# Expert phase: weight loads split by chunk and interleaved with pair loads; TensorE step rotated so the next tile's expert lookup and weight wait come earlier

A Trainium2 kernel in raw Bass, reviewed for correctness before it was run.

## The reference

~~~python
import numpy as np
import jax
import jax.numpy as jnp
def _softmax(x, axis=-1):
    return jax.nn.softmax(x, axis=axis)
def _gelu(x):
    return jax.nn.gelu(x, approximate=True)
def _silu(x):
    return jax.nn.silu(x)
def _sigmoid(x):
    return jax.nn.sigmoid(x)
def _layernorm(x, axis=-1, eps=1e-05):
    m = jnp.mean(x, axis=axis, keepdims=True)
    v = jnp.var(x, axis=axis, keepdims=True)
    return (x - m) / jnp.sqrt(v + eps)
def _scatter_add(tgt, idx, src, axis=0):
    return tgt.at[idx].add(src)
def _segment_sum(src, seg, n):
    return jax.ops.segment_sum(src, seg, n)
kernel_name = 'mk_xattn_ffn_d1_seqx_r2_f3125f'
def setup_inputs(seed: int=0):
    np.random.seed(seed)
    _w = jnp.asarray
    def _rec_inputs():
        import jax
        import jax.numpy as jnp
        _rk = jax.random.key(seed)
        x = -0.0005207 + 1.001 * jax.random.normal(jax.random.fold_in(_rk, 1), (8, 512, 512), jnp.float32)
        _lenS = 512 - jax.random.randint(jax.random.fold_in(_rk, 7), (8,), 0, max(1, 512 // 4) + 1, jnp.int32)
        _lenS2 = 512 - jax.random.randint(jax.random.fold_in(_rk, 8), (8,), 0, max(1, 512 // 4) + 1, jnp.int32)
        _ctx_1024P = jax.random.normal(jax.random.fold_in(_rk, 11), (8, 16, 512), jnp.float32)
        _ctx_1024c = jax.random.dirichlet(jax.random.fold_in(_rk, 511), 0.3 * jnp.ones((16,), jnp.float32), (8, 512))
        _ctx_1024t = jnp.einsum('bsk,bkd->bsd', _ctx_1024c, _ctx_1024P)
        _ctx_1024t = _ctx_1024t * jax.lax.rsqrt(jnp.mean(jnp.square(_ctx_1024t)) + 1e-12) * 0.953939
        ctx_1024 = -0.000514642 + 1.00011 * (_ctx_1024t + 0.3 * jax.random.normal(jax.random.fold_in(_rk, 611), (8, 512, 512), jnp.float32))
        _validS = jnp.arange(512)[None, :] < _lenS[:, None]
        _validS2 = jnp.arange(512)[None, :] < _lenS2[:, None]
        _causal = jnp.tril(jnp.ones((512, 512), dtype=bool))
        mask_1x1xSxS2_ik0 = jnp.where(jnp.broadcast_to(_validS2[0:1, None, None, :], (1, 1, 512, 512)), 0, 1).astype(jnp.int32)
        return (x, ctx_1024, mask_1x1xSxS2_ik0)
    x, ctx_1024, mask_1x1xSxS2_ik0 = _rec_inputs()
    def _L0_xattn_setup():
        import jax, jax.numpy as jnp
        import numpy as np
        import math
        D = 512
        H = 16
        KVH = 2
        DK = D // H
        REP = H // KVH
        def _rope(x, pos):
            dk = x.shape[-1]
            inv_freq = 1.0 / 10000.0 ** (jnp.arange(0, dk, 2, dtype=jnp.float32) / dk)
            freqs = pos.astype(jnp.float32)[:, None] * inv_freq[None, :]
            cos = jnp.cos(freqs)
            sin = jnp.sin(freqs)
            x1, x2 = jnp.split(x, 2, axis=-1)
            return jnp.concatenate([x1 * cos - x2 * sin, x2 * cos + x1 * sin], axis=-1)
        key = jax.random.key(seed)
        ks = jax.random.split(key, 7)
        B, L = (1, 1024)
        q = jax.random.normal(ks[0], (B, L, D), jnp.float32)
        k = jax.random.normal(ks[1], (B, L, D), jnp.float32)
        v = jax.random.normal(ks[2], (B, L, D), jnp.float32)
        mask = jnp.tril(jnp.ones((L, L), jnp.int32))[None, None]
        s = 1.0 / math.sqrt(D)
        wq = jax.random.normal(ks[3], (D, D), jnp.float32) * s
        wk = jax.random.normal(ks[4], (D, D // REP), jnp.float32) * s
        wv = jax.random.normal(ks[5], (D, D // REP), jnp.float32) * s
        wo = jax.random.normal(ks[6], (D, D), jnp.float32) * s
        return {'query': q, 'key': k, 'value': v, 'mask': mask, 'wq': wq, 'wk': wk, 'wv': wv, 'wo': wo}
    _L0_xattn_all = _L0_xattn_setup()
    _L0_xattn_in = {k: v for k, v in _L0_xattn_all.items() if k in ('wq', 'wk', 'wv', 'wo')}
    del _L0_xattn_all
    def _L0_ffn_setup():
        import jax, jax.numpy as jnp
        import numpy as np
        B, S, D = (2, 512, 512)
        E, K, F, FS = (8, 2, 256, 512)
        key = jax.random.key(seed)
        ks = jax.random.split(key, 9)
        s = lambda k, shape, fan: jax.random.normal(k, shape, jnp.float32) * fan ** (-0.5)
        return {'x': jax.random.normal(ks[0], (B, S, D), jnp.float32), 'Wr': s(ks[1], (D, E), D), 'Wg': s(ks[2], (E, D, F), D), 'Wu': s(ks[3], (E, D, F), D), 'Wd': s(ks[4], (E, F, D), F), 'Sg': s(ks[5], (D, FS), D), 'Su': s(ks[6], (D, FS), D), 'Sd': s(ks[7], (FS, D), FS), 'expert_bias': jnp.zeros((E,), jnp.float32)}
    _L0_ffn_all = _L0_ffn_setup()
    _L0_ffn_in = {k: v for k, v in _L0_ffn_all.items() if k in ('Wr', 'Wg', 'Wu', 'Wd', 'Sg', 'Su', 'Sd', 'expert_bias')}
    del _L0_ffn_all
    return {'x': x, 'ctx_1024': ctx_1024, 'mask_1x1xSxS2_ik0': mask_1x1xSxS2_ik0, 'L0_xattn_wq': _L0_xattn_in['wq'], 'L0_xattn_wk': _L0_xattn_in['wk'], 'L0_xattn_wv': _L0_xattn_in['wv'], 'L0_xattn_wo': _L0_xattn_in['wo'], 'L0_ffn_Wr': _L0_ffn_in['Wr'], 'L0_ffn_Wg': _L0_ffn_in['Wg'], 'L0_ffn_Wu': _L0_ffn_in['Wu'], 'L0_ffn_Wd': _L0_ffn_in['Wd'], 'L0_ffn_Sg': _L0_ffn_in['Sg'], 'L0_ffn_Su': _L0_ffn_in['Su'], 'L0_ffn_Sd': _L0_ffn_in['Sd'], 'L0_ffn_expert_bias': _L0_ffn_in['expert_bias']}
def reference(x, ctx_1024, mask_1x1xSxS2_ik0, L0_xattn_wq, L0_xattn_wk, L0_xattn_wv, L0_xattn_wo, L0_ffn_Wr, L0_ffn_Wg, L0_ffn_Wu, L0_ffn_Wd, L0_ffn_Sg, L0_ffn_Su, L0_ffn_Sd, L0_ffn_expert_bias):
    import jax
    import jax.numpy as jnp
    def _L0_xattn_ref(query, key, value, mask, wq, wk, wv, wo):
        import jax, jax.numpy as jnp
        import numpy as np
        import math
        D = 512
        H = 16
        KVH = 2
        DK = D // H
        REP = H // KVH
        def _rope(x, pos):
            dk = x.shape[-1]
            inv_freq = 1.0 / 10000.0 ** (jnp.arange(0, dk, 2, dtype=jnp.float32) / dk)
            freqs = pos.astype(jnp.float32)[:, None] * inv_freq[None, :]
            cos = jnp.cos(freqs)
            sin = jnp.sin(freqs)
            x1, x2 = jnp.split(x, 2, axis=-1)
            return jnp.concatenate([x1 * cos - x2 * sin, x2 * cos + x1 * sin], axis=-1)
        B, L, _ = query.shape
        Q = (query @ wq).reshape(B, L, H, DK).transpose(0, 2, 1, 3)
        K = (key @ wk).reshape(B, L, KVH, DK).transpose(0, 2, 1, 3)
        V = (value @ wv).reshape(B, L, KVH, DK).transpose(0, 2, 1, 3)
        K = jnp.repeat(K, REP, axis=1)
        V = jnp.repeat(V, REP, axis=1)
        pos = jnp.arange(L)
        Q = _rope(Q, pos)
        K = _rope(K, pos)
        scores = jnp.einsum('bhqd,bhkd->bhqk', Q, K) / math.sqrt(DK)
        scores = jnp.where(mask == 0, -1000000000.0, scores)
        attn = jax.nn.softmax(scores, axis=-1)
        out = jnp.einsum('bhqk,bhkd->bhqd', attn, V)
        out = out.transpose(0, 2, 1, 3).reshape(B, L, H * DK)
        return out @ wo
    def _L0_ffn_ref(x, Wr, Wg, Wu, Wd, Sg, Su, Sd, expert_bias):
        import jax, jax.numpy as jnp
        import numpy as np
        B, S, D = (2, 512, 512)
        E, K, F, FS = (8, 2, 256, 512)
        b, s, d = x.shape
        xf = x.reshape(-1, d)
        T = xf.shape[0]
        logits = xf @ Wr + expert_bias
        top_v, top_i = jax.lax.top_k(logits, K)
        probs = jax.nn.softmax(top_v, axis=-1)
        rw = jnp.zeros_like(logits).at[jnp.arange(T)[:, None], top_i].set(probs)
        gate = jnp.einsum('td,edf->tef', xf, Wg)
        up = jnp.einsum('td,edf->tef', xf, Wu)
        h = jax.nn.silu(gate) * up
        eo = jnp.einsum('tef,efd->ted', h, Wd)
        out = jnp.einsum('te,ted->td', rw, eo)
        out = out + jax.nn.silu(xf @ Sg) * (xf @ Su) @ Sd
        return out.reshape(b, s, d)
    x = x + _L0_xattn_ref(_layernorm(x, axis=-1), ctx_1024, ctx_1024, mask_1x1xSxS2_ik0, L0_xattn_wq, L0_xattn_wk, L0_xattn_wv, L0_xattn_wo)
    x = x + _L0_ffn_ref(_layernorm(x, axis=-1), L0_ffn_Wr, L0_ffn_Wg, L0_ffn_Wu, L0_ffn_Wd, L0_ffn_Sg, L0_ffn_Su, L0_ffn_Sd, L0_ffn_expert_bias)
    return x
_drawn_inputs = setup_inputs
def setup_inputs(seed=0):
    import zlib
    import numpy as np
    out = dict(_drawn_inputs(seed))
    spreads = {'L0_ffn_expert_bias': (0.0, 0.1)}
    factors = {}
    for name, (base, spread) in spreads.items():
        noise = np.random.default_rng([zlib.crc32(name.encode()), seed]).standard_normal(out[name].shape)
        drawn = base * np.exp(spread * noise) if base else spread * noise
        out[name] = jnp.asarray(drawn.astype(out[name].dtype))
    for name, factor in factors.items():
        out[name] = (out[name] * factor).astype(out[name].dtype)
    return out
~~~

## The kernel before

This version passed the check below.

Parts that the change does not touch are left out, as marked.

~~~python
import math
from contextlib import ExitStack
import numpy as np
import concourse.bass as bass
from concourse import mybir
F32, F32R, I32, U32 = mybir.dt.float32, mybir.dt.float32r, mybir.dt.int32, mybir.dt.uint32
ALU = mybir.AluOpType
ACT = mybir.ActivationFunctionType
P = 128
B, L, D = 8, 512, 512
TOKENS = B * L
TILES = TOKENS // P
TT = L // P
DC = D // P
H, KVH, DK = 16, 2, 32
REP = H // KVH
KV = KVH * DK
GH = P // DK
HG = H // GH
RING = GH + 2
E, F, FS = 8, 256, 512
FC = F // P
CW = 2 * F + D // FC
VISITS = TOKENS * 2 // P + E
SLOTS = E * TOKENS + (VISITS + 1) * P
NO_TOKEN = 1 << 20
EPS = 1e-5
MASKED = 2.0 ** 100
HUGE = 3.0e38
def alone(eng, passed):
    eng.sem_inc(passed, 1)
def tables(nc):
# ... lines 33 to 43 left out
    return dict(
# ... lines 45 to 48 left out
        columns=constant("c_columns", np.concatenate([np.arange(P)[:, None], np.tile(np.arange(E), (P, 1))], 1)),
# ... lines 50 to 52 left out
def attention_phase(nc, k, x_rows, ctx_rows, mask, wq, wk, wv, wo, x2_rows):
    with ExitStack() as ctx:
        def sb(name, shape, dt=F32):
            return ctx.enter_context(nc.sbuf_tensor("a_" + name, shape, dt))
# ... lines 57 to 91 left out
        psum = ctx.enter_context(nc.psum_tensor("a_psum", [P, 8, 512], F32))
# ... lines 93 to 99 left out
        s = {n: ctx.enter_context(nc.semaphore("a_" + n)) for n in names.split()}
        x_loaded, ctx_loaded, res_loaded, stored = (
            [ctx.enter_context(nc.semaphore(f"a_{n}{i}")) for i in range(2)] for n in ("x_in", "ctx_in", "x_res", "stored"))
        STATS, XN, XT, Q, KT, WO = ({slot: t for t, slot in enumerate(slots)} for slots in (
            (3, 4, 7, 8), (4, 5, 8, 9), (5, 6, 9, 10), (6, 7, 10, 11), (8, 9, 12, 13), (2, 3, 4, 5)))
        OUT_BANK = 5
# ... lines 106 to 111 left out
        ET, VT = evacuated(H * TT, True), evacuated(H * TT, False)
        def ring(h):
            return h % GH + (GH * (h // GH % 2) if h % GH < 2 else 0)
        def weigh_steps(part, h):
            g = h // GH - 1
            if g == -1:
                return [(g, c) for c in range(TT)] if h == 0 and part != "first" else [None] * TT
            return {0: [None, (g, 0), None, (g, 1)], 1: [None, (g, 2), None, (g, 3)]}.get(h % GH, [None] * TT)
        def scale_slot(part, h):
            if h == 1 and part != "first":
                return -1
            return h // GH - 1 if h % GH == 2 and h > GH else None
        def turns(first, last):
            order = []
# ... lines 126 to 156 left out
        KINDS = {"xT": (TT, 1, "xT_split"), "ctxT": (TT, 1, "ctxT_ready"), "q": (TT, 1, "q_rotated"), "kv": (TT, 1, "kv_read"),
# ... lines 158 to 173 left out
        with nc.Block() as block:
# ... lines 175 to 220 left out
            def _(pool):
# ... lines 222 to 241 left out
                def stack(b, par, h):
                    batch, at = (par, h) if h < H else (1 - par, h - H)
                    twice_q = q[:, batch, :, DK * at:DK * (at + 1)].unsqueeze(2).broadcast_to([P, TT, 2, DK])
                    if h == H:
# ... lines 246 to 363 left out
            def _(pe):
# ... lines 365 to 413 left out
                def scores(part, b, par, h, t):
                    batch, at = (par, h) if h < H else (1 - par, h - H)
                    if t == 0:
                        pe.wait_ge(s["qT_ready"], upto(b, "qT", h))
# ... lines 418 to 421 left out
                def turn_probs(part, b, h, c):
# ... lines 423 to 427 left out
                    if i >= 0 or part != "first":
                        back, i = (0, i) if i >= 0 else (1, i + H * TT)
                        if evacuated_by_act(i // TT, i % TT):
                            pe.wait_ge(s["t_freed_act"], b * ET + (evacuated(i + 1, True) - back * ET))
                        else:
                            pe.wait_ge(s["t_freed_vec"], b * VT + (evacuated(i + 1, False) - back * VT))
                    four(psum[:, t_bank(h, c)], lambda t: probs[:, h % 2, t, P * c:P * (c + 1)], ident).then_inc(s["t_filled"], 1)
                def weighted(b, par, g, c):
                    if c == 0:
                        pe.wait_ge(s["t_freed_act"], b * ET + evacuated(TT * GH * (g + 1), True))
                        pe.wait_ge(s["t_freed_vec"], b * VT + evacuated(TT * GH * (g + 1), False))
                        wait_count(pe, s["att_ready"], upto(b, "spread", g - 1))
                    batch, at = (par, g) if g >= 0 else (1 - par, g + HG)
                    for j in range(GH):
                        h = GH * at + j
# ... lines 443 to 532 left out
            def _(dve):
# ... lines 534 to 552 left out
                def rotate(src, table, t, heads, cos_part, sin_part):
                    halves = src.rearrange("p (h r d) -> p h r d", h=heads, r=2)
                    cos = table[:, t, 0].unsqueeze(1).broadcast_to([P, heads, DK])
                    sin = table[:, t, 1].rearrange("p (r d) -> p r d", r=2)
                    nc.vector.tensor_tensor(cos_part[:].rearrange("p (h d) -> p h d", h=heads), src.rearrange("p (h d) -> p h d", h=heads), cos, ALU.mult)
                    out = sin_part[:].rearrange("p (h r d) -> p h r d", h=heads, r=2)
                    nc.vector.tensor_tensor(out[:, :, 0], halves[:, :, 1], sin[:, 0].unsqueeze(1).broadcast_to([P, heads, DK // 2]), ALU.mult)
                    return nc.vector.tensor_tensor(out[:, :, 1], halves[:, :, 0], sin[:, 1].unsqueeze(1).broadcast_to([P, heads, DK // 2]), ALU.mult)
                def projected_kv(part, b, par, t):
                    n = upto(b, "kv", t)
# ... lines 563 to 672 left out
def shared_phase(nc, k, x2_rows, xn_rows, out_rows, wr, sg, su, sd, expert_bias, wg, wu, wd, pairs, halves, tile_table):
    with ExitStack() as ctx:
        def sb(name, shape, dt=F32):
            return ctx.enter_context(nc.sbuf_tensor("b_" + name, shape, dt))
        def sem(name):
            return ctx.enter_context(nc.semaphore("b_" + name))
# ... lines 679 to 694 left out
        hT_hi, hT_lo = sb("hT_hi", [P, FS], F32R), sb("hT_lo", [P, FS], F32R)
        w_raw, w_hi, w_lo = sb("w_raw", [P, 2, CW]), sb("w_hi", [P, 2, CW], F32R), sb("w_lo", [P, 2, CW], F32R)
        logits, best, best_at, best_f = sb("logits", [P, E]), sb("best", [P, E]), sb("best_at", [P, E], U32), sb("best_f", [P, 2])
        chosen, picked, counted = sb("chosen", [P, 2, E]), sb("picked", [P, E]), sb("counted", [P, E])
# ... lines 699 to 704 left out
        psum = ctx.enter_context(nc.psum_tensor("b_psum", [P, 8, 512], F32))
        XT, GATE, UP, DOWN, HT, LOGITS, RANK = 0, 1, 2, 3, 5, 6, 7
# ... lines 707 to 712 left out
        x_loaded, res_loaded, xn_stored, acc_stored, w_loaded, scattered = (
            [sem(f"{n}{i}") for i in range(2)] for n in ("x_in", "x_res", "xn_stored", "acc_stored", "w_in", "scattered"))
        def pipeline(eng, step):
            step(0, 0, True, False)
# ... lines 717 to 720 left out
        with nc.Block() as block:
            @block.sync
            def _(sp):
# ... lines 724 to 747 left out
                def step(n, q, first, last):
                    if first:
                        load_w(0, 0)
                    else:
                        sp.wait_ge(s["w_stored"], n * 32)
                        alone(sp, s["passed"])
# ... lines 754 to 760 left out
                    sp.wait_ge(s["w_ready"], n + 1)
                    sp.dma_start(halves[n, 0], w_hi[:, q].bitcast(F32)).then_inc(s["w_stored"], 16)
                    sp.dma_start(halves[n, 1], w_lo[:, q].bitcast(F32)).then_inc(s["w_stored"], 16)
                    if not first:
                        sp.wait_ge(s["acc_ready"], n)
# ... lines 766 to 778 left out
            def _(pool):
# ... lines 780 to 797 left out
                def step(n, q, first=False, last=False):
# ... lines 799 to 803 left out
                    alone(pool, s["passed"])
                    nc.gpsimd.tensor_copy(w_hi[:, q], w_raw[:, q]).then_inc(s["pool_step"], 1)
                    pool.wait_ge(s["pool_step"], n + 1)
                    nc.gpsimd.tensor_tensor(w_lo[:, q], w_raw[:, q], w_hi[:, q].bitcast(F32), ALU.subtract).then_inc(s["w_ready"], 1)
                    pool.wait_ge(s["w_ready"], n + 1)
                    pool.sem_inc(s["w_used"], 1)
# ... lines 810 to 822 left out
            def _(act):
# ... lines 824 to 837 left out
                def step(n, q, first, last):
                    if first:
# ... lines 840 to 842 left out
                        round_weights(sd_hi, 2)
                    else:
                        hidden_high(n - 1)
                    act.wait_ge(s["gate_filled"], n + 1)
# ... lines 847 to 853 left out
            def _(pe):
                pe.wait_ge(s["ident_in"], 16)
                def x_transposes(n, q):
                    pe.wait_ge(s["xn_ready"], n + 1)
                    if not isinstance(n, int) or n > 0:
# ... lines 859 to 878 left out
                def step(n, q, first, last):
                    if first:
                        x_transposes(0, 0)
                        pe.wait_ge(s["split"], 1)
                    else:
                        rank(n - 1)
                    pe.wait_ge(s["xT_rounded"], n + 1)
# ... lines 886 to 896 left out
                    if not last:
                        x_transposes(n + 1, 1 - q)
                    if not first:
                        down(n - 1, 1 - q)
# ... lines 901 to 908 left out
                nc.tensor.matmul(psum[:, RANK, 0:E], ones[:], counted[:], start=True, stop=True).then_inc(s["counts_filled"], 1)
            @block.vector
            def _(dve):
                dve.sem_inc(s["x_used"], 2)
                dve.sem_inc(s["res_used"], 2)
                count = [0]
                base = [0]
                def then(ins):
                    count[0] += 1
                    ins.then_inc(s["vec_step"], 1)
                    dve.wait_ge(s["vec_step"], base[0] + count[0])
                def moments_of(n, q):
                    dve.wait_ge(x_loaded[q], per_slot(n, q))
                    then(nc.vector.bn_stats(stats[:], x_in[:, q]))
                    alone(dve, s["passed"])
                    then(nc.vector.bn_aggr(moments[:], stats[:]))
                    nc.vector.tensor_scalar(moments[:, 1:2], moments[:, 1:2], EPS, None, ALU.add).then_inc(s["moments_ready"], 1)
                def normalise(n, q):
                    dve.wait_ge(s["rstd_ready"], n + 1)
                    dve.wait_ge(xn_stored[q], per_slot(n, q))
                    nc.vector.tensor_scalar(xn[:, q], x_in[:, q], moments[:, 0:1], rstd[:, q:q + 1], ALU.subtract, ALU.mult).then_inc(s["xn_ready"], 1)
                    dve.wait_ge(s["xn_ready"], n + 1)
                    dve.sem_inc(s["x_used"], 1)
                def split_weights(lo, hi, at):
                    dve.wait_ge(s["rounded"], at + 1)
                    nc.vector.tensor_tensor(lo[:], raw[:, at], hi[:].bitcast(F32), ALU.subtract).then_inc(s["split"], 1)
                def per_slot(n, q):
                    return (n - q) * 8 + 16
                def x_low(n):
                    dve.wait_ge(s["xT_rounded"], n + 1)
                    nc.vector.tensor_tensor(xT_lo[:], xT[:], xT_hi[:].bitcast(F32), ALU.subtract).then_inc(s["xT_split"], 1)
                def hidden_low(n):
                    dve.wait_ge(s["hT_rounded"], n + 1)
                    nc.vector.tensor_tensor(hT_lo[:], psum[:, HT], hT_hi[:].bitcast(F32), ALU.subtract).then_inc(s["hT_split"], 1)
                def add(n, q):
                    dve.wait_ge(s["down_filled"], n + 1)
                    dve.wait_ge(res_loaded[q], per_slot(n, q))
                    dve.wait_ge(acc_stored[q], per_slot(n, q))
                    nc.vector.tensor_tensor(acc[:, q], psum[:, DOWN + q], x_res[:, q], ALU.add).then_inc(s["acc_ready"], 1)
                    dve.wait_ge(s["acc_ready"], n + 1)
                    dve.sem_inc(s["res_used"], 1)
                def choose(n):
                    dve.wait_ge(s["logits_filled"], n + 1)
                    then(nc.vector.tensor_tensor(logits[:], psum[:, LOGITS, 0:E], router_bias[:], ALU.add))
                    alone(dve, s["passed"])
                    then(nc.vector.max(best[:], logits[:]))
                    nc.vector.tensor_tensor(gap[:], best[:, 1:2], best[:, 0:1], ALU.subtract).then_inc(s["gap_ready"], 1)
                    then(nc.vector.max_index(best_at[:], best[:], logits[:]))
                    then(nc.vector.tensor_copy(best_f[:], best_at[:, 0:2]))
                    nc.vector.tensor_scalar(chosen[:, 0], columns[:, 1:1 + E], best_f[:, 0:1], None, ALU.is_equal)
                    then(nc.vector.tensor_scalar(chosen[:, 1], columns[:, 1:1 + E], best_f[:, 1:2], None, ALU.is_equal))
                    nc.vector.tensor_tensor(picked[:], chosen[:, 0], chosen[:, 1], ALU.add).then_inc(s["picked_ready"], 1)
                def assign(n, q):
                    dve.wait_ge(s["e_gap_ready"], n + 1)
                    then(nc.vector.tensor_scalar(gate_sum[:], e_gap[:], 1.0, None, ALU.add))
                    then(nc.vector.reciprocal(gates[:, 0:1], gate_sum[:]))
                    then(nc.vector.tensor_tensor(gates[:, 1:2], gates[:, 0:1], e_gap[:], ALU.mult))
                    dve.wait_ge(s["rank_filled"], n + 1)
                    nc.vector.tensor_tensor_reduce(junk[:, 0], psum[:, RANK, 0:E], chosen[:, 0], 1.0, 0.0, ALU.mult, ALU.add, place[:, 0:1])
                    then(nc.vector.tensor_tensor_reduce(junk[:, 1], psum[:, RANK, 0:E], chosen[:, 1], 1.0, 0.0, ALU.mult, ALU.add, place[:, 1:2]))
                    then(nc.vector.scalar_tensor_tensor(slot_f[:], best_f[:], float(TOKENS), place[:], ALU.mult, ALU.add))
                    dve.wait_ge(s["pair_used"], n + 1)
                    nc.vector.tensor_copy(slot[:, q], slot_f[:])
                    nc.vector.tensor_copy(pair[:, q, :, 0], token[:].broadcast_to([P, 2]))
                    nc.vector.tensor_copy(pair[:, q, :, 1].bitcast(F32), gates[:])
                    then(nc.vector.tensor_tensor(counted[:], counted[:], picked[:], ALU.add))
                    nc.vector.tensor_scalar(token[:], token[:], float(P), None, ALU.add).then_inc(s["pair_ready"], 1)
                    dve.wait_ge(s["pair_ready"], n + 1)
                def step(n, q, first, last):
                    if first:
                        moments_of(0, 0)
                        normalise(0, 0)
                        split_weights(sg_lo, sg_hi, 0)
                        x_low(0)
                        moments_of(1, 1)
                        split_weights(su_lo, su_hi, 1)
                        normalise(1, 1)
                        split_weights(sd_lo, sd_hi, 2)
                        dve.wait_ge(s["const_in"], 48)
                        dve.wait_ge(s["bias_in"], 16)
                        nc.vector.memset(counted[:], 0.0)
                        then(nc.vector.tensor_copy(token[:], columns[:, 0:1]))
                        nc.vector.memset(best_f[:], 0.0).then_inc(s["consts_ready"], 1)
                    else:
                        hidden_low(n - 1)
                        if not last:
                            normalise(n + 1, 1 - q)
                    dve.wait_ge(s["squashed"], n + 1)
                    then(nc.vector.scalar_tensor_tensor(act_half[:], act_half[:], 1.0, psum[:, GATE], ALU.add, ALU.mult))
                    if not first:
                        assign(n - 1, 1 - q)
                    dve.wait_ge(s["up_filled"], n + 1)
                    nc.vector.scalar_tensor_tensor(hidden[:], act_half[:], 0.5, psum[:, UP], ALU.mult, ALU.mult).then_inc(s["hidden_ready"], 1)
                    if not last:
                        x_low(n + 1)
                    choose(n)
                    if not first:
                        add(n - 1, 1 - q)
                    if not last:
                        moments_of(n + 2, q)
                step(0, 0, True, False)
                start = count[0]
                with dve.Fori(0, (TILES - 2) // 2) as i:
                    base[0], count[0] = i * ROUTE_STEPS + start, 0
                    step(2 * i + 1, 1, False, False)
                    step(2 * i + 2, 0, False, False)
                    assert count[0] == ROUTE_STEPS, count[0]
                base[0], count[0] = (TILES - 2) // 2 * ROUTE_STEPS + start, 0
                step(TILES - 1, 1, False, True)
                hidden_low(TILES - 1)
                assign(TILES - 1, 1)
                add(TILES - 1, 1)
                dve.wait_ge(s["counts_filled"], 1)
                then(nc.vector.tensor_scalar(before[:, 0], psum[:, RANK, 0:E], float(P - 1), None, ALU.add))
                then(nc.vector.tensor_copy(counts_i[:, 0], before[:, 0]))
                then(nc.vector.tensor_scalar(counts_i[:, 1], counts_i[:, 0], P.bit_length() - 1, None, ALU.logical_shift_right))
                then(nc.vector.tensor_copy(n_tiles[:], counts_i[:, 1]))
                then(nc.vector.tensor_copy(ends[:, 0], n_tiles[:]))
                src = 0
                for shift in (1, 2, 4):
                    then(nc.vector.tensor_copy(ends[:, 1 - src, 0:shift], ends[:, src, 0:shift]))
                    then(nc.vector.tensor_tensor(ends[:, 1 - src, shift:E], ends[:, src, shift:E], ends[:, src, 0:E - shift], ALU.add))
                    src = 1 - src
                then(nc.vector.tensor_scalar(before[:, 0], ends[:, src], columns[:, 0:1], None, ALU.is_le))
                then(nc.vector.tensor_tensor_reduce(before[:, 1, 0:E - 1], before[:, 0, 0:E - 1], n_tiles[:, 0:E - 1], 1.0, 0.0, ALU.mult, ALU.add, table_f[:, 1:2]))
                then(nc.vector.tensor_reduce(table_f[:, 0:1], before[:, 0, 0:E - 1], mybir.AxisListType.X, ALU.add))
                then(nc.vector.tensor_tensor(table_f[:, 2:3], columns[:, 0:1], table_f[:, 1:2], ALU.subtract))
                then(nc.vector.tensor_scalar(table_f[:, 2:3], table_f[:, 2:3], float(P), None, ALU.mult))
                then(nc.vector.scalar_tensor_tensor(table_f[:, 1:2], table_f[:, 0:1], float(TOKENS), table_f[:, 2:3], ALU.mult, ALU.add))
                nc.vector.tensor_copy(table[:], table_f[:, 0:2]).then_inc(s["table_ready"], 1)
def experts_phase(nc, k, xn_rows, out, halves, pairs, tile_table):
    with ExitStack() as ctx:
        def sb(name, shape, dt=F32):
            return ctx.enter_context(nc.sbuf_tensor("e_" + name, shape, dt))
        def sem(name):
            return ctx.enter_context(nc.semaphore("e_" + name))
        CHUNKS = E * DC
        w_hi, w_lo = sb("w_hi", [P, CHUNKS, CW], F32R), sb("w_lo", [P, CHUNKS, CW], F32R)
        ident = sb("ident", [P, P])
        table = sb("table", [1, 2 * P], I32)
        pairs_sb = sb("pairs", [P, VISITS, 2], I32)
        take, current = sb("take", [P, 2], I32), sb("current", [P, 2, 2], I32)
        x = sb("x", [P, 2, D])
        xT_hi, xT_lo = sb("xT_hi", [P, D], F32R), sb("xT_lo", [P, D], F32R)
        hidden = sb("hidden", [P, F])
        hT_hi, hT_lo = sb("hT_hi", [P, F], F32R), sb("hT_lo", [P, F], F32R)
        y = sb("y", [P, D])
        psum = ctx.enter_context(nc.psum_tensor("e_psum", [P, 8, 512], F32))
        XT, GATE_UP, HT, DOWN = 0, 1, 3, 4
        names = "const_in table_in w_in cleared pair_in take_ready current_ready x_used xT_filled xT_rounded xT_split gate_filled squashed vec_step "
        names += "hidden_ready hT_filled hT_rounded hT_split down_filled y_ready y_used added passed"
        s = {n: sem(n) for n in names.split()}
        x_in = [sem(f"x_in{i}") for i in range(2)]
        def pipeline(eng, step):
            step(0, 0, True, False)
            with eng.Fori(0, (VISITS - 2) // 2) as i:
                step(2 * i + 1, 1, False, False)
                step(2 * i + 2, 0, False, False)
            step(VISITS - 1, 1, False, True)
        def per_slot(n, q):
            return (n - q) * 8 + 16
        with nc.Block() as block:
            @block.sync
            def _(sp):
                sp.dma_start(ident[:], k["ident"]).then_inc(s["const_in"], 16)
                sp.dma_start(table[:], tile_table.rearrange("(a n) -> a n", a=1)).then_inc(s["table_in"], 16)
                def load_weights(e, w, i):
                    sp.dma_start(w[:, DC * e:DC * (e + 1)].bitcast(F32), halves[DC * e:DC * (e + 1), i].rearrange("c p n -> p c n")).then_inc(s["w_in"], 16)
                def load_pairs(start, end):
                    with sp.Fori(start, end) as n:
                        row = sp.value_load(table[0:1, bass.ds(2 * n + 1, 1)], min_val=0, max_val=SLOTS - P)
                        sp.dma_start(pairs_sb[:, bass.ds(n, 1)], pairs[bass.ds(row, P)].unsqueeze(1)).then_inc(s["pair_in"], 16)
                        sp.wait_ge(s["pair_in"], 16 * n + 16)
                        alone(sp, s["passed"])
                load_weights(0, w_hi, 0)
                sp.wait_ge(s["table_in"], 16)
                load_pairs(0, 2)
                load_weights(0, w_lo, 1)
                load_pairs(2, VISITS // E)
                sp.wait_ge(s["w_in"], 32)
                for e in range(1, E):
                    load_weights(e, w_hi, 0)
                    load_weights(e, w_lo, 1)
                    load_pairs(VISITS // E * e, VISITS // E * (e + 1))
                    sp.wait_ge(s["w_in"], 32 * (e + 1))
            @block.gpsimd
            def _(pool):
                pool.wait_ge(s["cleared"], 1)
                def fetch(n, q):
                    pool.wait_ge(s["pair_in"], 16 * n + 16)
                    alone(pool, s["passed"])
                    pool.wait_ge(s["x_used"], n + 1)
                    alone(pool, s["passed"])
                    nc.gpsimd.tensor_copy(take[:, q:q + 1], pairs_sb[:, bass.ds(n, 1), 0]).then_inc(s["take_ready"], 1)
                    pool.wait_ge(s["take_ready"], n + 1)
                    alone(pool, s["passed"])
                    pool.indirect_dma_start(out=x[:, q], out_offset=None, in_=xn_rows, in_offset=bass.IndirectOffsetOnAxis(ap=take[:, q:q + 1], axis=0),
                                            bounds_check=TOKENS - 1, oob_is_err=False).then_inc(x_in[q], 16)
                def give(n, q):
                    pool.wait_ge(s["y_ready"], n + 2)
                    alone(pool, s["passed"])
                    pool.indirect_dma_start(out=out, out_offset=bass.IndirectOffsetOnAxis(ap=current[:, q, 0:1], axis=0), in_=y[:], in_offset=None,
                                            bounds_check=TOKENS - 1, oob_is_err=False, compute_op=ALU.add).then_inc(s["added"], 16)
                def given(n):
                    pool.wait_ge(s["added"], 16 * n + 16)
                    pool.sem_inc(s["y_used"], 1)
                    alone(pool, s["passed"])
                def current_pairs(n, q):
                    nc.gpsimd.tensor_copy(current[:, q], pairs_sb[:, bass.ds(n, 1)].rearrange("p a w -> p (a w)")).then_inc(s["current_ready"], 1)
                def step(n, q, fetches=True, goes_on=True):
                    give(n, q)
                    if fetches:
                        fetch(n + 4, q)
                    given(n)
                    if goes_on:
                        current_pairs(n + 2, q)
                pool.sem_inc(s["y_used"], 1)
                fetch(0, 0)
                fetch(1, 1)
                current_pairs(0, 0)
                current_pairs(1, 1)
                fetch(2, 0)
                fetch(3, 1)
                with pool.Fori(0, (VISITS - 4) // 2) as i:
                    step(2 * i, 0)
                    step(2 * i + 1, 1)
                step(VISITS - 4, 0, fetches=False)
                step(VISITS - 3, 1, fetches=False)
                step(VISITS - 2, 0, fetches=False, goes_on=False)
                step(VISITS - 1, 1, fetches=False, goes_on=False)
            @block.scalar
            def _(act):
                act.sem_inc(s["y_ready"], 1)
                def x_high(n):
                    act.wait_ge(s["xT_filled"], n + 1)
                    nc.scalar.activation(xT_hi[:], psum[:, XT], ACT.Copy).then_inc(s["xT_rounded"], 1)
                def weigh(n, q):
                    act.wait_ge(s["down_filled"], n + 1)
                    act.wait_ge(s["current_ready"], n + 1)
                    act.wait_ge(s["y_used"], n + 1)
                    nc.scalar.activation(y[:], psum[:, DOWN], ACT.Copy, scale=current[:, q, 1:2].bitcast(F32)).then_inc(s["y_ready"], 1)
                def step(n, q, first, last):
                    if first:
                        x_high(0)
                    act.wait_ge(s["gate_filled"], n + 1)
                    nc.scalar.activation(hidden[:], psum[:, GATE_UP, 0:F], ACT.Tanh, scale=0.5).then_inc(s["squashed"], 1)
                    if not last:
                        x_high(n + 1)
                    if not first:
                        weigh(n - 1, 1 - q)
                    act.wait_ge(s["hT_filled"], n + 1)
                    nc.scalar.activation(hT_hi[:], psum[:, HT, 0:F], ACT.Copy).then_inc(s["hT_rounded"], 1)
                pipeline(act, step)
                weigh(VISITS - 1, 1)
            @block.tensor
            def _(pe):
                pe.wait_ge(s["const_in"], 16)
                pe.wait_ge(s["table_in"], 16)
                def x_transposes(n, q):
                    pe.wait_ge(x_in[q], per_slot(n, q))
                    for c in range(DC):
                        last = nc.tensor.transpose(psum[:, XT, P * c:P * (c + 1)], x[:, q, P * c:P * (c + 1)], ident[:])
                    last.then_inc(s["xT_filled"], 1)
                def expert_of(n):
                    return pe.value_load(table[0:1, bass.ds(2 * n, 1)], min_val=0, max_val=E - 1)
                def three(out, lh, ll, rh, rl, start, stop):
                    nc.tensor.matmul(out, lh, rh, start=start, stop=False)
                    nc.tensor.matmul(out, lh, rl, start=False, stop=False)
                    return nc.tensor.matmul(out, ll, rh, start=False, stop=stop)
                def down(n, e):
                    pe.wait_ge(s["hT_rounded"], n + 1)
                    pe.wait_ge(s["hT_split"], n + 1)
                    pe.wait_ge(s["y_ready"], n + 1)
                    for j in range(FC):
                        at = bass.ds(DC * e + FC * j, FC)
                        last = three(psum[:, DOWN], hT_hi[:, P * j:P * (j + 1)], hT_lo[:, P * j:P * (j + 1)],
                                     w_hi[:, at, 2 * F:CW], w_lo[:, at, 2 * F:CW], j == 0, j == FC - 1)
                    last.then_inc(s["down_filled"], 1)
                def step(n, q, first, last):
                    if first:
                        x_transposes(0, 0)
                    e = expert_of(n)
                    pe.wait_ge(s["w_in"], 32 * e + 32)
                    pe.wait_ge(s["xT_rounded"], n + 1)
                    pe.wait_ge(s["xT_split"], n + 1)
                    for c in range(DC):
                        at = bass.ds(DC * e + c, 1)
                        mm = three(psum[:, GATE_UP], xT_hi[:, P * c:P * (c + 1)], xT_lo[:, P * c:P * (c + 1)],
                                   w_hi[:, at, 0:2 * F], w_lo[:, at, 0:2 * F], c == 0, c == DC - 1)
                    mm.then_inc(s["gate_filled"], 1)
                    if not last:
                        x_transposes(n + 1, 1 - q)
                    if not first:
                        down(n - 1, expert_of(n - 1))
                    pe.wait_ge(s["hidden_ready"], n + 1)
                    for j in range(FC):
                        mm = nc.tensor.transpose(psum[:, HT, P * j:P * (j + 1)], hidden[:, j:F:FC], ident[:])
                    mm.then_inc(s["hT_filled"], 1)
                pipeline(pe, step)
                down(VISITS - 1, expert_of(VISITS - 1))
            @block.vector
            def _(dve):
                nc.vector.memset(x[:], 0.0).then_inc(s["cleared"], 1)
                dve.sem_inc(s["x_used"], 2)
                def x_low(n):
                    dve.wait_ge(s["xT_rounded"], n + 1)
                    dve.sem_inc(s["x_used"], 1)
                    nc.vector.tensor_tensor(xT_lo[:], psum[:, XT], xT_hi[:].bitcast(F32), ALU.subtract).then_inc(s["xT_split"], 1)
                def step(n, q, first, last):
                    if first:
                        x_low(0)
                    dve.wait_ge(s["squashed"], n + 1)
                    nc.vector.scalar_tensor_tensor(hidden[:], hidden[:], 1.0, psum[:, GATE_UP, 0:F], ALU.add, ALU.mult).then_inc(s["vec_step"], 1)
                    dve.wait_ge(s["vec_step"], n + 1)
                    nc.vector.scalar_tensor_tensor(hidden[:], hidden[:], 0.5, psum[:, GATE_UP, F:2 * F], ALU.mult, ALU.mult).then_inc(s["hidden_ready"], 1)
                    if not last:
                        x_low(n + 1)
                    dve.wait_ge(s["hT_rounded"], n + 1)
                    nc.vector.tensor_tensor(hT_lo[:], psum[:, HT, 0:F], hT_hi[:].bitcast(F32), ALU.subtract).then_inc(s["hT_split"], 1)
                pipeline(dve, step)
ROUTE_STEPS = 28
def build(nc, x, ctx, mask, wq, wk, wv, wo, wr, wg, wu, wd, sg, su, sd, expert_bias, out):
    def scratch(name, shape, dt=F32):
        return nc.dram_tensor(name, shape, dt, kind="Internal").ap()
    def tiles(rows):
        return rows.rearrange("(t p) d -> t p d", p=P)
    x2, xn = scratch("x2_rows", (TOKENS, D)), scratch("xn_rows", (TOKENS, D))
    halves = scratch("w_halves", (E * DC, 2, P, CW))
    pairs, tile_table = scratch("pairs", (SLOTS, 2), I32), scratch("tile_table", (2 * P,), I32)
    out_rows = out.rearrange("b l d -> (b l) d")
    k = tables(nc)
    attention_phase(nc, k, tiles(x.rearrange("b l d -> (b l) d")), tiles(ctx.rearrange("b l d -> (b l) d")), mask, wq, wk, wv, wo, tiles(x2))
    shared_phase(nc, k, tiles(x2), tiles(xn), tiles(out_rows), wr, sg, su, sd, expert_bias, wg, wu, wd, pairs, halves, tile_table)
    experts_phase(nc, k, xn, out_rows, halves, pairs, tile_table)
_INS = ["x", "ctx_1024", "mask_1x1xSxS2_ik0"] + [f"L0_xattn_{n}" for n in ("wq", "wk", "wv", "wo")]
_INS += [f"L0_ffn_{n}" for n in ("Wr", "Wg", "Wu", "Wd", "Sg", "Su", "Sd", "expert_bias")]
def kernel(**inputs):
    import numpy as _np
    import concourse.bacc as _bacc
    from concourse import mybir as _mybir
    from concourse.bass_utils import run_bass_kernel_spmd as _run
    nc = _bacc.Bacc("TRN2", target_bir_lowering=False, num_devices=1)
    arrays, args = {}, []
    for name in _INS:
        a = _np.ascontiguousarray(inputs[name])
        arrays[f"in_{name}"] = a
        args.append(nc.dram_tensor(f"in_{name}", a.shape, _mybir.dt.from_np(a.dtype), kind="ExternalInput").ap())
    out = nc.dram_tensor("out_0", (B, L, D), _mybir.dt.float32, kind="ExternalOutput").ap()
    build(nc, *args, out)
    return _run(nc, [arrays], core_ids=[0]).results[0]["out_0"]
~~~

## The change

Each expert's weights now arrive as eight transfers of one 128 x 768 chunk half, instead of two large ones. The short pair loads are spread between them, so a pair load never queues behind a whole expert. On TensorE, the expert number of tile n+1 is read and its weights are awaited before the down projection of tile n-1. The gate and up matmuls of tile n+1 can then follow the hidden transposes of tile n with no register load or weight wait between them.

~~~diff
--- before.py
+++ after.py
@@ -1042,8 +1042,9 @@
             return ctx.enter_context(nc.sbuf_tensor("e_" + name, shape, dt))
         def sem(name):
             return ctx.enter_context(nc.semaphore("e_" + name))
         CHUNKS = E * DC
+        PER_EXPERT = 2 * DC * 16
         w_hi, w_lo = sb("w_hi", [P, CHUNKS, CW], F32R), sb("w_lo", [P, CHUNKS, CW], F32R)
         ident = sb("ident", [P, P])
         table = sb("table", [1, 2 * P], I32)
         pairs_sb = sb("pairs", [P, VISITS, 2], I32)
@@ -1071,27 +1072,31 @@
             @block.sync
             def _(sp):
                 sp.dma_start(ident[:], k["ident"]).then_inc(s["const_in"], 16)
                 sp.dma_start(table[:], tile_table.rearrange("(a n) -> a n", a=1)).then_inc(s["table_in"], 16)
-                def load_weights(e, w, i):
-                    sp.dma_start(w[:, DC * e:DC * (e + 1)].bitcast(F32), halves[DC * e:DC * (e + 1), i].rearrange("c p n -> p c n")).then_inc(s["w_in"], 16)
+                def load_weights(e, c):
+                    for i, w in enumerate((w_hi, w_lo)):
+                        sp.dma_start(w[:, DC * e + c].bitcast(F32), halves[DC * e + c, i]).then_inc(s["w_in"], 16)
                 def load_pairs(start, end):
                     with sp.Fori(start, end) as n:
                         row = sp.value_load(table[0:1, bass.ds(2 * n + 1, 1)], min_val=0, max_val=SLOTS - P)
                         sp.dma_start(pairs_sb[:, bass.ds(n, 1)], pairs[bass.ds(row, P)].unsqueeze(1)).then_inc(s["pair_in"], 16)
                         sp.wait_ge(s["pair_in"], 16 * n + 16)
                         alone(sp, s["passed"])
-                load_weights(0, w_hi, 0)
+                load_weights(0, 0)
+                load_weights(0, 1)
                 sp.wait_ge(s["table_in"], 16)
                 load_pairs(0, 2)
-                load_weights(0, w_lo, 1)
+                load_weights(0, 2)
+                load_weights(0, 3)
                 load_pairs(2, VISITS // E)
-                sp.wait_ge(s["w_in"], 32)
+                sp.wait_ge(s["w_in"], PER_EXPERT)
                 for e in range(1, E):
-                    load_weights(e, w_hi, 0)
-                    load_weights(e, w_lo, 1)
-                    load_pairs(VISITS // E * e, VISITS // E * (e + 1))
-                    sp.wait_ge(s["w_in"], 32 * (e + 1))
+                    tiles = VISITS // E * e
+                    for c in range(DC):
+                        load_weights(e, c)
+                        load_pairs(tiles + 2 * c, tiles + (2 * c + 2 if c + 1 < DC else VISITS // E))
+                        sp.wait_ge(s["w_in"], PER_EXPERT * e + 32 * (c + 1))
             @block.gpsimd
             def _(pool):
                 pool.wait_ge(s["cleared"], 1)
                 def fetch(n, q):
@@ -1183,28 +1188,36 @@
                         at = bass.ds(DC * e + FC * j, FC)
                         last = three(psum[:, DOWN], hT_hi[:, P * j:P * (j + 1)], hT_lo[:, P * j:P * (j + 1)],
                                      w_hi[:, at, 2 * F:CW], w_lo[:, at, 2 * F:CW], j == 0, j == FC - 1)
                     last.then_inc(s["down_filled"], 1)
-                def step(n, q, first, last):
-                    if first:
-                        x_transposes(0, 0)
-                    e = expert_of(n)
-                    pe.wait_ge(s["w_in"], 32 * e + 32)
+                def gate_up(n, e):
                     pe.wait_ge(s["xT_rounded"], n + 1)
                     pe.wait_ge(s["xT_split"], n + 1)
                     for c in range(DC):
                         at = bass.ds(DC * e + c, 1)
                         mm = three(psum[:, GATE_UP], xT_hi[:, P * c:P * (c + 1)], xT_lo[:, P * c:P * (c + 1)],
                                    w_hi[:, at, 0:2 * F], w_lo[:, at, 0:2 * F], c == 0, c == DC - 1)
                     mm.then_inc(s["gate_filled"], 1)
+                def weights_there(e):
+                    pe.wait_ge(s["w_in"], PER_EXPERT * e + PER_EXPERT)
+                def step(n, q, first, last):
+                    if first:
+                        x_transposes(0, 0)
+                        e = expert_of(0)
+                        weights_there(e)
+                        gate_up(0, e)
                     if not last:
                         x_transposes(n + 1, 1 - q)
+                        e = expert_of(n + 1)
+                        weights_there(e)
                     if not first:
                         down(n - 1, expert_of(n - 1))
                     pe.wait_ge(s["hidden_ready"], n + 1)
                     for j in range(FC):
                         mm = nc.tensor.transpose(psum[:, HT, P * j:P * (j + 1)], hidden[:, j:F:FC], ident[:])
                     mm.then_inc(s["hT_filled"], 1)
+                    if not last:
+                        gate_up(n + 1, e)
                 pipeline(pe, step)
                 down(VISITS - 1, expert_of(VISITS - 1))
             @block.vector
             def _(dve):
~~~

## The check

The check is the build for the chip, then a run in the instruction-level simulator with its race detector on. The run must end, and the outputs must be finite and agree with the reference within bounds. The ways it can end:

A. it passes
B. a data race: two accesses to the same memory (SBUF, PSUM or DRAM) that nothing orders, a PSUM bank conflict among them
C. a semaphore race: a wait that different increments can meet, or an increment or clear that is not ordered with a wait and can change what the wait sees
D. deadlock or hang: instructions wait on each other for ever, whether the build finds the cycle, the simulator stops, or the run times out
E. NaN or inf turns up in an output or on the way
F. wrong values: finite, but they differ from the reference by more than the check allows
G. a read of memory that was never written or still holds another tile's data, or an access out of bounds
H. the build refuses the kernel: no space, an operand or instruction that the hardware rules do not allow, or a check of the builder such as low-precision accumulation
I. the chip stops the program with an error

## The review, before the run

**Counts on `w_in`.** `load_weights(e, c)` issues two DMAs of 16, so a chunk adds 32 and an expert adds 128. This matches `PER_EXPERT = 2 * DC * 16`.
- Expert 0 has eight DMAs in flight, and SP waits for exactly 128, which needs all of them.
- For e >= 1 only two are in flight before `PER_EXPERT * e + 32 * (c + 1)`. The wait at c = 3 is 128(e+1).
- No DMA of expert e+1 is issued before every byte of expert e has landed. TensorE's `PER_EXPERT * e + PER_EXPERT` therefore cannot be met by another expert's partial increments.
- The largest value is 1024, below the 1152 that `pair_in` already reaches.

**Pair ranges.** `VISITS` is 72, nine per expert. Expert 0 covers 0–2 and 2–9. Later experts cover 9e + {0–2, 2–4, 4–6, 6–9}. Every n in 0..71 is loaded once and in order, so `16 * n + 16` still holds.

**Shapes.** `w[:, DC * e + c]` and `halves[DC * e + c, i]` are both [128, 768]. `halves[n, 0]` is already used this way in the shared phase. The bytes land where the rearranged load put them.

**TensorE order.** The old stream was gate(n), xT(n+1), down(n-1), HT(n), then gate(n+1). The new one is xT(n+1), down(n-1), HT(n), gate(n+1), with gate(0) peeled into the first step. The matmul order is therefore identical. Steps 1..70 run in the loop, step 70 issues gate(71), and step 71 issues none. `e` is unbound in step 71 but also unused there.

**PSUM banks.**
- GATE_UP: gate(n+1) follows `pe.wait_ge(s["hidden_ready"], n + 1)`. VectorE raises that after its last read of tile n, having waited on `squashed`, so ScalarE's read is covered too.
- XT: xT(n+1) follows gate(n), which waited for `xT_rounded` and `xT_split` at n+1.
- HT: down(n-1) waits for `hT_rounded` and `hT_split` at n before HT(n) is written.
- DOWN: `y_ready` at n means weigh(n-2) has read the bank.

**SBUF reuse.**
- `xT_hi` and `xT_lo` are rewritten after `gate_filled` n+1, directly on ScalarE and through `squashed` on VectorE.
- `hidden` is rewritten by the Tanh after `gate_filled` n+2, which follows HT(n) on TensorE.
- `hT_hi` and `hT_lo` are rewritten after `hT_filled` n+1, which follows down(n-1).
- Each expert has its own slice of `w_hi` and `w_lo`, so weights are never overwritten.

**Deadlock.** The weight wait now precedes down(n-1), so it can delay `down_filled`, `y_ready` and Pool. SP waits only on `table_in`, `pair_in` and `w_in`, all raised by its own DMAs, so no cycle can close. Pool's `fetch(n + 4, q)` needs xT(n+2). That transpose needs fetch(n+2), issued two Pool steps earlier, and nothing later from Pool.

**Read before load.** down(n-1) uses an expert whose weights were awaited two tiles before. gate(n+1) uses the same `e` that `weights_there(e)` checked.

**Numerics.** The products, their order and the start/stop flags are unchanged.

**Least trusted place.** `e` of tile n+1 now stays live across a second `value_load`, `down(n - 1, expert_of(n - 1))`. If the two loads shared a register, gate(n+1) would use expert e(n-1) at each boundary. Each `value_load` returns its own value and bacc allocates registers by need, so two live values should be safe.

A smaller doubt is a register-valued wait directly before a `value_load`. Earlier code already places such waits before register arithmetic, as in `wait xT_split` followed by the `at` offsets. SP also grows from 9 short loops to 30, which could strain a builder that never frees registers.

Chances: A 87%, B 2%, C 2%, D 2%, E 0.5%, F 2%, G 1%, H 3%, I 0.5%.

Forecast: A

## The result

The version passed the check.

## Why

The run shows the whole kernel passes. The line arguments below come from the code, and no run with a part left out is shown.

**Weight semaphore.** Many DMAs add 16 to `w_in`, so a threshold is safe only if later DMAs cannot help to meet it.
- A chunk is two DMAs, 32 in all. An expert is 128, as in `PER_EXPERT = 2 * DC * 16`.
- For e >= 1, SP issues two and then stops at `sp.wait_ge(s["w_in"], PER_EXPERT * e + 32 * (c + 1))`. That value equals everything issued so far.
- Expert 0 has eight DMAs outstanding, and the wait is for all 128.
- So when TensorE passes `pe.wait_ge(s["w_in"], PER_EXPERT * e + PER_EXPERT)`, the increments are those of experts 0 to e.
- Slip (not run): keeping `32 * e + 32` on TensorE would release expert 0 after a quarter of its increments. Dropping SP's last `w_in` wait of an expert would take away this direct guard against the next expert's increments.

**Pair loads.** The ranges 0–2, 2–9, then 9e + {0–2, 2–4, 4–6, 6–9} cover 0 to 71 once and in order. `sp.wait_ge(s["pair_in"], 16 * n + 16)` counts by tile number, so a gap would leave that wait short (not run).

**Rotated TensorE step.** The matmul order is as before; only the expert lookup and the weight wait moved.
- GATE_UP is rewritten by `gate_up(n + 1, e)`, after `pe.wait_ge(s["hidden_ready"], n + 1)`. VectorE raises that with its last read of the bank, and it had already waited on `squashed`.
- XT is rewritten after gate(n), which waited on `xT_rounded` and `xT_split` for tile n.
- Slip (not run): placing gate(n+1) before the `hidden_ready` wait would drop this direct guard. What would be left is gate(n+1)'s own wait on `xT_split`, which VectorE raises in `x_low(n + 1)`, later in its program order than those reads.

**Trip ends.** Step 0 issues gate(0) and gate(1). Loop steps 1 to 70 issue gate(2) to gate(71). Step 71 skips it under `if not last`. Each tile gets one `gate_filled`.

**Two expert numbers at once.** `e` for tile n+1 must survive `expert_of(n - 1)`. A lost value would give a tile the wrong expert's weights at a boundary. A token's two choices differ, so no expert holds more than 4096 of the 8192 pairs, and at least one boundary exists. The pass therefore exercises this case.

**No cycle.** In TensorE's step, `weights_there(e)` stands before `down(n - 1, ...)`. SP's block, which raises `w_in`, waits only on `table_in`, `pair_in` and `w_in`, all raised by its own DMAs. So TensorE may wait for SP, but SP never waits for TensorE.

The evidence does not settle whether the new order is faster, nor how the builder assigned the two registers.

## On a chip

The Trainium skill's page on DMA bandwidth and descriptors says DMAs in flight that share a semaphore can fill each other's counts; here SP's weight waits ask for every increment issued, so by the code that hazard is closed on a chip too. Nothing shown gives a chip run or a time, so the benefit of finer transfers and the earlier weight wait is open.

## The review in hindsight

The forecast of A was right. The deciding step was to compare each `w_in` threshold with everything issued up to it: "TensorE's `PER_EXPERT * e + PER_EXPERT` therefore cannot be met by another expert's partial increments." The second was to write out the old and new TensorE streams and see that the matmul order is the same, so each bank's ordering could be checked against waits that already existed.

The place it trusted least, `e` live across a second `value_load`, was a fair choice. It was closed by how the builder works rather than by a line of the kernel; the pass now backs it.

Two thin spots can be named. The deadlock paragraph says xT(n+2) needs fetch(n+2) and nothing later from Pool, but does not show the second path: on TensorE it also stands after down(n-1). That waits for `y_ready` at n, hence weigh(n-2), hence `given(n - 3)`. This is earlier in Pool's order than fetch(n+2), so the statement holds. The SBUF list also leaves out the two `x` slots. They are guarded by `pool.wait_ge(s["x_used"], n + 1)`, which VectorE raises after `xT_rounded`.

## What to carry to other kernels

When one large DMA becomes several on a shared semaphore, recompute every wait on it, and check that each threshold equals all that was issued before it and that the issuer holds back later DMAs until it is met. The DMA page of the Trainium skill gives the reason: increments of a later transfer can fill the count of an earlier one. When a loop body is rotated, write out the old and new instruction streams of that engine with the first and last trips. Then recheck each bank's last reader, and each value that now lives across another load.
